# Five-phase graph network: layer norm, gather, segment mean, node and edge matmuls

A Trainium2 kernel in raw Bass, and a series of changes to it. Each change is traced through the code, then its result is given.

The kernel normalises node features, then runs five phases that each gather source features per edge, sum them per destination block, scale by inverse degree and multiply by weights. Edges come in groups of 1024 through the four-slot buffer `ring`; each of `STEPS` steps pairs one group with one 128-node block, and the tensor engine multiplies a one-hot matrix built by the vector engine with the slot into one of two `sum_ps` banks. The vector engine adds each result into `hz`, and in phase 0 into `side` too, and turns of seven blocks are then scaled, transposed through `zT_ps`, multiplied into `out_ps` and finished. SP loads edge attributes and stores tables, GpSimd gathers and clears sums, and the scalar engine stages indices and copies transposes. Counting semaphores order all of it: `s_mm` counts steps, `s_in` landed groups, `s_add` added steps, and `free_i` holds the `s_mm` count at which a slot may be refilled.

## The inputs

The reference program's inputs, by name, type and shape:

~~~text
x: float32 [12500, 64]
src: int32 [200000]
dst: int32 [200000]
edge_attr_64: float32 [200000, 64]
L0_gnn_w_self1: float32 [64, 64]
L0_gnn_w_nei1: float32 [64, 64]
L0_gnn_b1: float32 [64]
L0_gnn_w_self2: float32 [64, 64]
L0_gnn_w_nei2: float32 [64, 64]
L0_gnn_b2: float32 [64]
L0_gnn_w_self3: float32 [64, 64]
L0_gnn_w_nei3: float32 [64, 64]
L0_gnn_b3: float32 [64]
L1_gnn_W1: float32 [192, 64]
L1_gnn_b1: float32 [64]
L1_gnn_W2: float32 [192, 64]
L1_gnn_b2: float32 [64]
~~~

## The kernel

This version passes the check below.

~~~python
from contextlib import ExitStack
import concourse.bass as bass
from concourse import mybir
P = 128
ALU = mybir.AluOpType
ACT = mybir.ActivationFunctionType
F32 = mybir.dt.float32
I32 = mybir.dt.int32
U32 = mybir.dt.uint32
AX_X = mybir.AxisListType.X
EPS = 1e-5
U = 8
RING = 4
TB = 7
PHASES = 5
def gnn_stack(nc, x, src, dst, edge_attr, L0_w_self1, L0_w_nei1, L0_b1, L0_w_self2, L0_w_nei2,
              L0_b2, L0_w_self3, L0_w_nei3, L0_b3, L1_W1, L1_b1, L1_W2, L1_b2, out):
    N, F = x.shape
    E, = src.shape
    GE = P * U
    GROUPS = -(-E // GE)
    FULL = E // GE
    TAIL_P = (E - FULL * GE) // U
    BLOCKS = -(-N // P)
    TAIL_N = N - (BLOCKS - 1) * P
    STEPS = GROUPS + BLOCKS
    TURNS = BLOCKS // TB
    ROUNDS = GROUPS // RING
    GW = F + F + 4
    SIDE = F + 1
    assert FULL + 1 == GROUPS and (E - FULL * GE) % U == 0 and GROUPS % RING == 0
    assert BLOCKS % (2 * TB) == 0 and STEPS % 2 == 0 and P < GROUPS <= 2 * P and F == 64
    G2 = GROUPS - P
    HALF = BLOCKS // 2
    src_full = src[0:FULL * GE].rearrange("(g q) -> g q", q=GE)
    dst_full = dst[0:FULL * GE].rearrange("(g q) -> g q", q=GE)
    src_tail = src[FULL * GE:E].rearrange("(g q) -> g q", g=1)
    dst_tail = dst[FULL * GE:E].rearrange("(g q) -> g q", g=1)
    ea_rows = edge_attr.rearrange("(p u) f -> p u f", u=U)
    table = [nc.dram_tensor(f"node_table{ph}", (BLOCKS * P, F), F32, kind="Internal").ap()
             for ph in range(PHASES)]
    table_blocks = [t.rearrange("(b p) f -> p b f", p=P) for t in table]
    with ExitStack() as ctx:
        def sb(name, shape, dt=F32):
            return ctx.enter_context(nc.sbuf_tensor(name, shape, dt))
        def ps(name, shape):
            return ctx.enter_context(nc.psum_tensor(name, shape, F32))
        def sem(name):
            return ctx.enter_context(nc.semaphore(name))
        hz = sb("hz", [P, BLOCKS + 1, 2 * F])
        hz_flat = hz[:, :, :].rearrange("p b f -> p (b f)")
        side = sb("side", [P, BLOCKS + 1, SIDE])
        side_flat = side[:, :, :].rearrange("p b f -> p (b f)")
        res = sb("res", [P, BLOCKS, F])
        edge_term = [side, sb("edge_term1", [P, BLOCKS, F])]
        inv_deg = sb("inv_deg", [P, BLOCKS])
        ring = sb("ring", [P, RING, U, GW])
        ring_flat = ring[:, :, :, :].rearrange("p r u w -> p (r u w)")
        onehot = sb("onehot", [P, 2, U, P])
        src_i = sb("src_i", [P, GROUPS * U], I32)
        dst_f = sb("dst_f", [P, GROUPS * U])
        stage = sb("stage", [P, RING, U], I32)
        zT = sb("zT", [P, 2, TB * P])
        raw = edge_term[1][:, 0:2 * 2 * GE // F, :].rearrange("p b f -> p (b f)").bitcast(
            I32).rearrange("p (a c q) -> p a c q", a=2, c=2)
        raw_f = hz_flat[:, 0:2 * 2 * GE].rearrange("p (a c q) -> p a c q", a=2, c=2)
        zs = sb("zs", [P, 2, TB, 2 * F])
        ident = sb("ident", [P, P])
        ones = sb("ones", [P, P])
        zeros = sb("zeros", [P, F])
        iota_q = sb("iota_q", [P, P])
        iota_k = sb("iota_k", [P, STEPS])
        iota_g = sb("iota_g", [P, 2])
        block_base = sb("block_base", [P, BLOCKS + 1])
        last_block = sb("last_block", [P, 2], I32)
        stair = sb("stair", [P, 2])
        past = sb("past", [P, 2, STEPS])
        t_f = sb("t_f", [1, STEPS])
        t_i = sb("t_i", [1, STEPS], I32)
        slot_i = sb("slot_i", [1, STEPS], I32)
        slot_off = sb("slot_off", [1, STEPS], I32)
        d_f = sb("d_f", [1, STEPS])
        d_i = sb("d_i", [1, STEPS], I32)
        last_f = sb("last_f", [P, 2])
        free_i = sb("free_i", [1, GROUPS + RING], I32)
        w_node = sb("w_node", [P, PHASES, F])
        w_edge = sb("w_edge", [F, 2, F])
        b_row = sb("b_row", [1, PHASES, F])
        bias = sb("bias", [P, PHASES, F])
        mean = sb("mean", [P, BLOCKS])
        rstd = sb("rstd", [P, BLOCKS])
        eps = sb("eps", [P, 1])
        ring_cols = U * GW
        zT_ps = ps("zT_ps", [P, 2, 1024])
        out_ps = ps("out_ps", [P, 2, 512])
        sum_ps = ps("sum_ps", [P, 2, 512])
        s_raw = sem("raw_loaded")
        s_x = sem("x_loaded")
        s_x2 = sem("x_second_half_loaded")
        s_eps = sem("eps_set")
        s_lb = sem("last_block_ready")
        s_side = sem("side_added")
        s_pre = sem("node_with_bias")
        s_w = sem("weights_loaded")
        s_pad = sem("padding_set")
        s_const = sem("constants_set")
        s_id0 = sem("ident_cleared")
        s_rawf = sem("raw_as_float")
        s_rT = sem("raw_transposed")
        s_rTc = sem("raw_transposed_copied")
        s_stair = sem("stair_ready")
        s_past = sem("past_ready")
        s_tps = sem("step_table_in_psum")
        s_tab = sem("tables_ready")
        s_bps = sem("bias_in_psum")
        s_bias = sem("bias_ready")
        s_v = sem("vector_chain")
        s_ctr = sem("ln_centred")
        s_sq = sem("ln_squared")
        s_var = sem("ln_variance")
        s_std = sem("ln_std")
        s_h = sem("features_ready")
        s_tw = [sem(f"table{ph}_written") for ph in range(PHASES)]
        s_staged = sem("indices_staged")
        s_land = [sem(f"slot{r}_gathered") for r in range(RING)]
        s_ea = [sem(f"slot{r}_edge_attr") for r in range(RING)]
        s_in = sem("groups_in")
        s_zeros = sem("zeros_set")
        s_go = sem("group_gathers_begun")
        s_hot = sem("onehot_ready")
        s_mm = sem("step_multiplied")
        s_add = sem("step_added")
        s_zero = sem("sums_zeroed")
        s_invdeg = sem("inv_deg_ready")
        s_scaled = sem("sums_scaled")
        s_hc = sem("features_copied")
        s_es = sem("edge_sums_scaled")
        s_zt = sem("z_transposed")
        s_ztc = sem("z_transposed_copied")
        s_nm = sem("node_multiplied")
        s_fin = sem("node_finished")
        s_et = sem("edge_transposed")
        s_etc = sem("edge_transposed_copied")
        s_em = sem("edge_multiplied")
        s_ef = sem("edge_term_ready")
        s_out = sem("out_written")
        idx_ps = zT_ps[:, :, :].rearrange("p b (u g) -> p (b u) g", g=256)
        ZEROED = [4, 4 + TURNS, 4 + 2 * TURNS, 6 + 2 * TURNS, 6 + 3 * TURNS]
        WPARTS = 2 * 3 + 2 * 2 + PHASES
        def halves(t, c, f0, f1):
            return t[:, c * HALF:(c + 1) * HALF, f0:f1]
        def turn_blocks(t, j, f0, f1):
            return t[:, bass.ds(j * TB, TB), f0:f1]
        def over_features(col, n, f=F):
            return col.unsqueeze(2).to_broadcast([P, n, f])
        block = ctx.enter_context(nc.Block())
        @block.sync
        def _(sp):
            sp.wait_ge(s_pad, 3)
            for a, (full, tail) in enumerate(((src_full, src_tail), (dst_full, dst_tail))):
                sp.dma_start(raw[:, a, 0, :], full[0:P, :]).then_inc(s_raw, 16)
                sp.dma_start(raw[0:G2 - 1, a, 1, :], full[P:FULL, :]).then_inc(s_raw, 16)
                sp.dma_start(raw[G2 - 1:G2, a, 1, 0:TAIL_P * U], tail).then_inc(s_raw, 16)
            sp.dma_start(halves(res, 0, 0, F),
                         x[0:HALF * P, :].rearrange("(b p) f -> p b f", p=P)).then_inc(s_x, 16)
            sp.dma_start(res[:, HALF:BLOCKS - 1, :],
                         x[HALF * P:(BLOCKS - 1) * P, :].rearrange("(b p) f -> p b f", p=P)
                         ).then_inc(s_x2, 16)
            sp.dma_start(res[0:TAIL_N, BLOCKS - 1, :], x[(BLOCKS - 1) * P:N, :]).then_inc(s_x2, 16)
            for ph, (ws, wn) in enumerate(((L0_w_self1, L0_w_nei1), (L0_w_self2, L0_w_nei2),
                                           (L0_w_self3, L0_w_nei3))):
                sp.dma_start(w_node[0:F, ph, :], ws).then_inc(s_w, 16)
                sp.dma_start(w_node[F:2 * F, ph, :], wn).then_inc(s_w, 16)
            for n, w in enumerate((L1_W1, L1_W2)):
                sp.dma_start(w_node[:, 3 + n, :], w[0:2 * F, :]).then_inc(s_w, 16)
                sp.dma_start(w_edge[:, n, :], w[2 * F:3 * F, :]).then_inc(s_w, 16)
            for ph, b in enumerate((L0_b1, L0_b2, L0_b3, L1_b1, L1_b2)):
                sp.dma_start(b_row[0:1, ph, :], b.rearrange("(a f) -> a f", a=1)).then_inc(s_w, 16)
            def store_halves(ph, n_before):
                for c in range(2):
                    sp.wait_ge(s_h, n_before + c + 1)
                    sp.dma_start(halves(table_blocks[ph], c, 0, F), halves(hz, c, 0, F)
                                 ).then_inc(s_tw[ph], 16)
            def store_turns(ph, dest):
                with sp.Fori(0, TURNS) as j:
                    sp.wait_ge(s_fin, TURNS * ph + j + 1)
                    sp.dma_start(turn_blocks(dest, j, 0, F), turn_blocks(hz, j, 0, F)
                                 ).then_inc(s_tw[ph + 1], 16)
            store_halves(0, 0)
            def load_edge_attr(i, r, parts):
                freed = sp.value_load(free_i[0:1, bass.ds(i * RING + r, 1)], min_val=1,
                                      max_val=STEPS + 1)
                sp.wait_ge(s_mm, freed)
                sp.dma_start(ring[0:parts, r, :, F:2 * F],
                             ea_rows[bass.ds((i * RING + r) * P, parts), :, :]).then_inc(s_ea[r], 16)
            sp.wait_ge(s_tab, 1)
            sp.wait_ge(s_const, 2)
            with sp.Fori(0, ROUNDS - 1) as i:
                for r in range(RING):
                    load_edge_attr(i, r, P)
            for r in range(RING):
                load_edge_attr(ROUNDS - 1, r, P if r < RING - 1 else TAIL_P)
            store_turns(0, table_blocks[1])
            store_turns(1, table_blocks[2])
            store_halves(3, 2)
            store_turns(3, table_blocks[4])
            def store_out(j, nb):
                sp.wait_ge(s_fin, TURNS * (PHASES - 1) + j + 1)
                sp.dma_start(out[bass.ds(j * TB * P, nb * P), :].rearrange("(b p) f -> p b f", p=P),
                             res[:, bass.ds(j * TB, nb), :]).then_inc(s_out, 16)
            with sp.Fori(0, TURNS - 1) as j:
                store_out(j, TB)
            store_out(TURNS - 1, TB - 1)
            sp.dma_start(out[(BLOCKS - 1) * P:N, :], res[0:TAIL_N, BLOCKS - 1, :]).then_inc(s_out, 16)
            sp.wait_ge(s_out, 16 * (TURNS + 1))
        @block.gpsimd
        def _(pool):
            pool.memset(ident[:, :], 0.0).then_inc(s_id0, 1)
            pool.wait_ge(s_id0, 1)
            pool.affine_select(out=ident[:, :], in_=ident[:, :], compare_op=ALU.not_equal, fill=1.0,
                               base=0, pattern=[[-1, P]], channel_multiplier=1).then_inc(s_const, 1)
            pool.memset(zeros[:, :], 0.0).then_inc(s_zeros, 1)
            pool.wait_ge(s_zeros, 1)
            pool.memset(ring[:, :, :, :], 1.0).then_inc(s_const, 1)
            for t, pattern, cm in ((iota_k, [[1, STEPS]], 0), (iota_g, [[P, 2]], 1),
                                   (iota_q, [[1, P]], 0), (block_base, [[P, BLOCKS + 1]], 0)):
                pool.iota(t[:, :], pattern=pattern, base=0, channel_multiplier=cm,
                          allow_small_or_imprecise_dtypes=True).then_inc(s_const, 1)
            pool.memset(hz[:, BLOCKS, F:2 * F], 0.0).then_inc(s_zero, 1)
            pool.memset(side[:, :, :], 0.0).then_inc(s_zero, 1)
            def zero_halves(n_before):
                for c in range(2):
                    pool.wait_ge(s_h, n_before + c + 1)
                    pool.memset(halves(hz, c, F, 2 * F), 0.0).then_inc(s_zero, 1)
            def gather_group(ph, i, r):
                pool.wait_ge(s_staged, GROUPS * ph + i * RING + r + 1)
                freed = pool.value_load(free_i[0:1, bass.ds(i * RING + r, 1)], min_val=1,
                                        max_val=STEPS + 1)
                pool.wait_ge(s_mm, freed + STEPS * ph)
                pool.sem_inc(s_go, 1)
                for u in range(U):
                    pool.indirect_dma_start(
                        ring[:, r, u, 0:F], None, table[ph],
                        bass.IndirectOffsetOnAxis(ap=stage[:, r, u:u + 1].bitcast(U32), axis=0)
                    ).then_inc(s_land[r], 16)
            def copy_features(ph, j, b, warm):
                if warm:
                    pool.wait_ge(s_zt, TURNS * ph + j - 1)
                pool.tensor_copy(zs[:, b, :, 0:F], turn_blocks(hz, j, 0, F)).then_inc(s_hc, 1)
            def zero_sums(ph, j):
                pool.wait_ge(s_scaled, TURNS * ph + j + 1)
                pool.tensor_copy(turn_blocks(hz, j, F, 2 * F),
                                 zeros[:, :].unsqueeze(1).to_broadcast([P, TB, F])
                                 ).then_inc(s_zero, 1)
            zero_halves(0)
            for ph in range(PHASES):
                if ph == 0:
                    pool.wait_ge(s_tab, 1)
                    pool.wait_ge(s_const, 2)
                pool.wait_ge(s_tw[ph], 16 * (2 if ph in (0, 3) else TURNS))
                with pool.Fori(0, ROUNDS) as i:
                    for r in range(RING):
                        gather_group(ph, i, r)
                pool.wait_ge(s_add, STEPS * (ph + 1) + 2)
                for b in range(2):
                    copy_features(ph, b, b, False)
                    if ph not in (2, 4):
                        zero_sums(ph, b)
                with pool.Fori(1, TURNS // 2) as i:
                    for b in range(2):
                        copy_features(ph, i * 2 + b, b, True)
                        if ph not in (2, 4):
                            zero_sums(ph, i * 2 + b)
                if ph == 2:
                    zero_halves(2)
        @block.scalar
        def _(act):
            def ln_act(n_before):
                for c in range(2):
                    act.wait_ge(s_ctr, n_before + c + 1)
                    act.activation(halves(hz, c, F, 2 * F), halves(hz, c, 0, F), ACT.Square
                                   ).then_inc(s_sq, 1)
                for c in range(2):
                    act.wait_ge(s_var, n_before + c + 1)
                    act.activation(rstd[:, c * HALF:(c + 1) * HALF], rstd[:, c * HALF:(c + 1) * HALF],
                                   ACT.Sqrt, bias=eps[:, :], scale=1.0 / F).then_inc(s_std, 1)
            def stage_indices(ph, i, r):
                act.copy(stage[:, r, :], src_i[:, bass.ds((i * RING + r) * U, U)]
                         ).then_inc(s_staged, 1)
            def pass_on(ph, i, r):
                act.wait_ge(s_land[r], 16 * U * (ROUNDS * ph) + 16 * U * i + 16 * U)
                if ph == 0:
                    act.wait_ge(s_ea[r], 16 * i + 16)
                act.sem_inc(s_in, 1)
            def copy_transposed(ph, j, b, warm):
                act.wait_ge(s_zt, TURNS * ph + j + 1)
                if warm:
                    act.wait_ge(s_nm, TURNS * ph + j - 1)
                act.copy(zT[:, b, :], zT_ps[:, b, 0:TB * P]).then_inc(s_ztc, 1)
            act.wait_ge(s_eps, 1)
            ln_act(0)
            act.wait_ge(s_rTc, 2)
            for ph in range(PHASES):
                for r in range(RING):
                    stage_indices(ph, 0, r)
                if ph == 1:
                    def copy_edge(j, b, warm):
                        act.wait_ge(s_et, j + 1)
                        if warm:
                            act.wait_ge(s_em, j - 1)
                        act.copy(zT[0:F, b, :], zT_ps[0:F, b, 0:TB * P]).then_inc(s_etc, 1)
                    for b in range(2):
                        copy_edge(b, b, False)
                    with act.Fori(1, TURNS // 2) as i:
                        for b in range(2):
                            copy_edge(i * 2 + b, b, True)
                with act.Fori(1, ROUNDS) as i:
                    for r in range(RING):
                        pass_on(ph, i - 1, r)
                        stage_indices(ph, i, r)
                for r in range(RING):
                    pass_on(ph, ROUNDS - 1, r)
                for b in range(2):
                    copy_transposed(ph, b, b, False)
                with act.Fori(1, TURNS // 2) as i:
                    for b in range(2):
                        copy_transposed(ph, i * 2 + b, b, True)
                if ph == 2:
                    ln_act(2)
        @block.vector
        def _(dve):
            chained = [0]
            def link(ins):
                chained[0] += 1
                ins.then_inc(s_v, 1)
                dve.wait_ge(s_v, chained[0])
            PAD0 = (G2 - 1) // 32 * 32
            dve.memset(raw[PAD0:G2, 0, 1, :], 0).then_inc(s_pad, 1)
            dve.memset(raw[PAD0:G2, 1, 1, :], -1).then_inc(s_pad, 1)
            dve.memset(res[:, BLOCKS - 1, :], 0.0).then_inc(s_pad, 1)
            dve.memset(eps[:, :], EPS).then_inc(s_eps, 1)
            link(dve.memset(ones[:, :], 1.0))
            link(dve.memset(free_i[:, :], 1))
            def ln_centre(c):
                m = mean[:, c * HALF:(c + 1) * HALF]
                link(dve.tensor_reduce(m, halves(res, c, 0, F), AX_X, ALU.add))
                link(dve.tensor_scalar(m, m, -1.0 / F, None, ALU.mult))
                dve.tensor_tensor(halves(hz, c, 0, F), halves(res, c, 0, F),
                                  over_features(m, HALF), ALU.add).then_inc(s_ctr, 1)
            def ln_rest(n_before):
                for c in range(2):
                    dve.wait_ge(s_sq, n_before + c + 1)
                    dve.tensor_reduce(rstd[:, c * HALF:(c + 1) * HALF], halves(hz, c, F, 2 * F), AX_X,
                                      ALU.add).then_inc(s_var, 1)
                for c in range(2):
                    r = rstd[:, c * HALF:(c + 1) * HALF]
                    dve.wait_ge(s_std, n_before + c + 1)
                    link(dve.reciprocal(r, r))
                    dve.scalar_tensor_tensor(halves(hz, c, 0, F), halves(hz, c, 0, F), 0.0,
                                             over_features(r, HALF), ALU.max, ALU.mult
                                             ).then_inc(s_h, 1)
            dve.wait_ge(s_raw, 6 * 16)
            for c, n in enumerate((P, G2)):
                dve.tensor_copy(raw_f[0:n, :, c, :], raw[0:n, :, c, :]).then_inc(s_rawf, 1)
                dve.tensor_scalar(last_block[0:n, c:c + 1], raw[0:n, 1, c, GE - 1:GE],
                                  P.bit_length() - 1, None, ALU.arith_shift_right
                                  ).then_inc(s_lb, 1)
            dve.wait_ge(s_const, 6)
            dve.wait_ge(s_lb, 2)
            for c, n in enumerate((P, G2)):
                link(dve.tensor_copy(last_f[0:n, c:c + 1], last_block[0:n, c:c + 1]))
                dve.tensor_tensor(stair[0:n, c:c + 1], last_f[0:n, c:c + 1], iota_g[0:n, c:c + 1],
                                  ALU.add).then_inc(s_stair, 1)
            dve.wait_ge(s_stair, 2)
            for c, n in enumerate((P, G2)):
                dve.tensor_scalar(past[0:n, c, :], iota_k[0:n, :], stair[0:n, c:c + 1], None,
                                  ALU.is_gt).then_inc(s_past, 1)
            dve.wait_ge(s_tps, 1)
            link(dve.tensor_copy(t_f[:, :], sum_ps[0:1, 0, 0:STEPS]))
            link(dve.tensor_copy(t_i[:, :], t_f[:, :]))
            link(dve.tensor_scalar(slot_i[:, :], t_i[:, :], RING - 1, None, ALU.bitwise_and))
            link(dve.tensor_scalar(slot_off[:, :], slot_i[:, :], float(ring_cols), None, ALU.mult))
            link(dve.tensor_tensor(d_f[:, :], iota_k[0:1, :], t_f[:, :], ALU.subtract))
            link(dve.tensor_copy(d_i[:, :], d_f[:, :]))
            link(dve.tensor_scalar(free_i[:, RING:RING + GROUPS], sum_ps[0:1, 1, 0:GROUPS], 2.0, None,
                                   ALU.add))
            for a, t in enumerate((src_i, dst_f)):
                dve.wait_ge(s_rT, a + 1)
                dve.tensor_copy(t[:, :].rearrange("p (g u) -> p u g", u=U),
                                idx_ps[:, :, 0:GROUPS]).then_inc(s_rTc, 1)
            dve.wait_ge(s_rTc, 2)
            dve.engine_nop().then_inc(s_tab, 1)
            dve.wait_ge(s_x, 16)
            ln_centre(0)
            dve.wait_ge(s_x2, 32)
            ln_centre(1)
            ln_rest(0)
            dve.wait_ge(s_bps, 1)
            dve.tensor_copy(bias[:, :, :].rearrange("p a f -> p (a f)"), out_ps[:, 0, 0:PHASES * F]
                            ).then_inc(s_bias, 1)
            dve.wait_ge(s_bias, 1)
            def make_onehot(ph, k, b, warm):
                t = dve.value_load(t_i[0:1, bass.ds(k, 1)], min_val=0, max_val=GROUPS - 1)
                d = dve.value_load(d_i[0:1, bass.ds(k, 1)], min_val=0, max_val=BLOCKS)
                if warm:
                    dve.wait_ge(s_mm, STEPS * ph + k)
                dve.scalar_tensor_tensor(
                    onehot[:, b, :, :],
                    iota_q[:, :].unsqueeze(1).to_broadcast([P, U, P]),
                    block_base[:, bass.ds(d, 1)],
                    dst_f[:, bass.ds(t * U, U)].unsqueeze(2).to_broadcast([P, U, P]),
                    ALU.add, ALU.is_equal).then_inc(s_hot, 1)
            def add_step(ph, k, b):
                d = dve.value_load(d_i[0:1, bass.ds(k, 1)], min_val=0, max_val=BLOCKS)
                dve.wait_ge(s_mm, STEPS * ph + k + 2)
                dve.wait_ge(s_add, STEPS * ph + k + 2)
                o = hz_flat[:, bass.ds(d * 2 * F + F, F)]
                if ph == 0:
                    s = side_flat[:, bass.ds(d * SIDE, SIDE)]
                    dve.tensor_tensor(s, s, sum_ps[:, b, F:F + SIDE], ALU.add).then_inc(s_side, 1)
                    dve.wait_ge(s_side, k + 1)
                dve.tensor_tensor(o, o, sum_ps[:, b, 0:F], ALU.add).then_inc(s_add, 1)
            def scale(ph, j, b, warm):
                if warm:
                    dve.wait_ge(s_zt, TURNS * ph + j - 1)
                dve.tensor_tensor(zs[:, b, :, F:2 * F], turn_blocks(hz, j, F, 2 * F),
                                  over_features(inv_deg[:, bass.ds(j * TB, TB)], TB), ALU.mult
                                  ).then_inc(s_scaled, 1)
            def finish(ph, j, b):
                dve.wait_ge(s_nm, TURNS * ph + j + 1)
                h = turn_blocks(hz, j, 0, F)
                y = out_ps[:, b, 0:TB * F].rearrange("p (b f) -> p b f", f=F)
                if ph < 3:
                    term = bias[:, ph, :].unsqueeze(1).to_broadcast([P, TB, F])
                else:
                    term = turn_blocks(edge_term[ph - 3], j, 0, F)
                dve.tensor_tensor(h, y, term, ALU.add).then_inc(s_pre, 1)
                dve.wait_ge(s_pre, TURNS * ph + j + 1)
                if ph == 2:
                    r = turn_blocks(res, j, 0, F)
                    dve.tensor_tensor(r, r, h, ALU.add).then_inc(s_fin, 1)
                elif ph == 4:
                    r = turn_blocks(res, j, 0, F)
                    dve.scalar_tensor_tensor(r, h, 0.0, r, ALU.max, ALU.add).then_inc(s_fin, 1)
                else:
                    dve.tensor_scalar(h, h, 0.0, None, ALU.max).then_inc(s_fin, 1)
            def scale_edge(j, b, warm):
                if warm:
                    dve.wait_ge(s_et, j - 1)
                dve.tensor_tensor(zs[:, b, :, 0:F], turn_blocks(side, j, 0, F),
                                  over_features(inv_deg[:, bass.ds(j * TB, TB)], TB), ALU.mult
                                  ).then_inc(s_es, 1)
            def finish_edge(j):
                dve.wait_ge(s_em, j + 1)
                for n in range(2):
                    ins = dve.tensor_tensor(
                        turn_blocks(edge_term[n], j, 0, F),
                        out_ps[:, n, 0:TB * F].rearrange("p (b f) -> p b f", f=F),
                        bias[:, 3 + n, :].unsqueeze(1).to_broadcast([P, TB, F]), ALU.add)
                ins.then_inc(s_ef, 1)
            for ph in range(PHASES):
                if ph == 1:
                    dve.engine_nop().then_inc(s_ef, 1)
                    for b in range(2):
                        scale_edge(b, b, False)
                    with dve.Fori(0, TURNS // 2 - 1) as i:
                        for b in range(2):
                            scale_edge(i * 2 + b + 2, b, True)
                            finish_edge(i * 2 + b)
                    for b in range(2):
                        finish_edge(TURNS - 2 + b)
                dve.wait_ge(s_zero, ZEROED[ph])
                if ph == 0:
                    dve.engine_nop().then_inc(s_add, 2)
                make_onehot(ph, 0, 0, False)
                with dve.Fori(0, STEPS // 2 - 1) as i:
                    for b in range(2):
                        make_onehot(ph, i * 2 + b + 1, 1 - b, True)
                        add_step(ph, i * 2 + b, b)
                make_onehot(ph, STEPS - 1, 1, True)
                for b in range(2):
                    add_step(ph, STEPS - 2 + b, b)
                dve.wait_ge(s_add, STEPS * (ph + 1) + 2)
                if ph == 0:
                    link(dve.tensor_scalar(inv_deg[:, :], side[:, 0:BLOCKS, F], 1.0, None, ALU.max))
                    link(dve.reciprocal(inv_deg[:, :], inv_deg[:, :]))
                for b in range(2):
                    scale(ph, b, b, False)
                with dve.Fori(0, TURNS // 2 - 1) as i:
                    for b in range(2):
                        scale(ph, i * 2 + b + 2, b, True)
                        finish(ph, i * 2 + b, b)
                for b in range(2):
                    finish(ph, TURNS - 2 + b, b)
                if ph == 2:
                    dve.wait_ge(s_fin, TURNS * 3)
                    for c in range(2):
                        ln_centre(c)
                    ln_rest(2)
        @block.tensor
        def _(pe):
            pe.wait_ge(s_const, 6)
            pe.wait_ge(s_past, 2)
            for c, n in enumerate((P, G2)):
                pe.matmul(sum_ps[0:1, 1, c * P:c * P + n], stair[0:n, c:c + 1], ident[0:n, 0:n],
                          start=True, stop=True)
            for c, n in enumerate((P, G2 - 1)):
                last = pe.matmul(sum_ps[0:1, 0, 0:STEPS], ones[0:n, 0:1], past[0:n, c, :],
                                 start=c == 0, stop=c == 1)
            last.then_inc(s_tps, 1)
            pe.wait_ge(s_rawf, 2)
            for a in range(2):
                if a:
                    pe.wait_ge(s_rTc, a)
                for c, n in enumerate((P, G2)):
                    for u in range(U):
                        last = pe.transpose(
                            idx_ps[:, u, c * P:c * P + n],
                            raw_f[0:n, a, c, :].rearrange("g (p u) -> g u p", u=U)[:, u, :],
                            ident[0:n, 0:n])
                last.then_inc(s_rT, 1)
            pe.wait_ge(s_w, 16 * WPARTS)
            pe.matmul(out_ps[:, 0, 0:PHASES * F], ones[0:1, :],
                      b_row[:, :, :].rearrange("a b f -> a (b f)"), start=True, stop=True
                      ).then_inc(s_bps, 1)
            pe.wait_ge(s_tab, 1)
            pe.sem_inc(s_mm, 1)
            def multiply_step(ph, k, b):
                t = pe.value_load(t_i[0:1, bass.ds(k, 1)], min_val=0, max_val=GROUPS - 1)
                slot = pe.value_load(slot_off[0:1, bass.ds(k, 1)], min_val=0,
                                     max_val=(RING - 1) * ring_cols)
                pe.wait_ge(s_in, t + GROUPS * ph + 1)
                pe.wait_ge(s_hot, STEPS * ph + k + 1)
                pe.wait_ge(s_add, STEPS * ph + k + 1)
                w = F + SIDE if ph == 0 else F
                for u in range(U):
                    last = pe.matmul(sum_ps[:, b, 0:w], onehot[:, b, u, :],
                                     ring_flat[:, bass.ds(slot + u * GW, w)],
                                     start=u == 0, stop=u == U - 1)
                last.then_inc(s_mm, 1)
            def transpose_turn(ph, j, b):
                pe.wait_ge(s_scaled, TURNS * ph + j + 1)
                pe.wait_ge(s_hc, TURNS * ph + j + 1)
                for n in range(TB):
                    last = pe.transpose(zT_ps[:, b, n * P:(n + 1) * P], zs[:, b, n, :], ident[:, :])
                last.then_inc(s_zt, 1)
            def multiply_turn(ph, j, b, warm):
                pe.wait_ge(s_ztc, TURNS * ph + j + 1)
                if warm:
                    pe.wait_ge(s_fin, TURNS * ph + j - 1)
                for n in range(TB):
                    last = pe.matmul(out_ps[:, b, n * F:(n + 1) * F], zT[:, b, n * P:(n + 1) * P],
                                     w_node[:, ph, :], start=True, stop=True)
                last.then_inc(s_nm, 1)
            def transpose_edge(j, b):
                pe.wait_ge(s_es, j + 1)
                for n in range(TB):
                    last = pe.transpose(zT_ps[:, b, n * P:(n + 1) * P], zs[:, b, n, :], ident[:, :])
                last.then_inc(s_et, 1)
            def multiply_edge(j, b):
                pe.wait_ge(s_etc, j + 1)
                pe.wait_ge(s_ef, j + 1)
                for n in range(2 * TB):
                    t, w = n % TB, n // TB
                    last = pe.matmul(out_ps[:, w, t * F:(t + 1) * F], zT[0:F, b, t * P:(t + 1) * P],
                                     w_edge[:, w, :], start=True, stop=True)
                last.then_inc(s_em, 1)
            for ph in range(PHASES):
                if ph == 1:
                    for b in range(2):
                        transpose_edge(b, b)
                    with pe.Fori(0, TURNS // 2 - 1) as i:
                        for b in range(2):
                            multiply_edge(i * 2 + b, b)
                            transpose_edge(i * 2 + b + 2, b)
                    for b in range(2):
                        multiply_edge(TURNS - 2 + b, b)
                with pe.Fori(0, STEPS // 2) as i:
                    for b in range(2):
                        multiply_step(ph, i * 2 + b, b)
                for b in range(2):
                    transpose_turn(ph, b, b)
                for b in range(2):
                    multiply_turn(ph, b, b, False)
                    transpose_turn(ph, b + 2, b)
                with pe.Fori(1, TURNS // 2 - 1) as i:
                    for b in range(2):
                        multiply_turn(ph, i * 2 + b, b, True)
                        transpose_turn(ph, i * 2 + b + 2, b)
                for b in range(2):
                    multiply_turn(ph, TURNS - 2 + b, b, True)
_INS = ['x', 'src', 'dst', 'edge_attr_64', 'L0_gnn_w_self1', 'L0_gnn_w_nei1', 'L0_gnn_b1',
        'L0_gnn_w_self2', 'L0_gnn_w_nei2', 'L0_gnn_b2', 'L0_gnn_w_self3', 'L0_gnn_w_nei3',
        'L0_gnn_b3', 'L1_gnn_W1', 'L1_gnn_b1', 'L1_gnn_W2', 'L1_gnn_b2']
def kernel(**inputs):
    import numpy as _np
    import concourse.bacc as _bacc
    from concourse import mybir as _mybir
    from concourse.bass_utils import run_bass_kernel_spmd as _run
    nc = _bacc.Bacc("TRN2", target_bir_lowering=False, num_devices=1)
    arrays, args = {}, []
    for name in _INS:
        a = _np.ascontiguousarray(inputs[name])
        arrays[f"in_{name}"] = a
        args.append(nc.dram_tensor(f"in_{name}", a.shape, _mybir.dt.from_np(a.dtype),
                                   kind="ExternalInput").ap())
    out = nc.dram_tensor("out_nodes", inputs['x'].shape, F32, kind="ExternalOutput").ap()
    gnn_stack(nc, *args, out)
    r = _run(nc, [arrays], core_ids=[0])
    return r.results[0]["out_nodes"]
~~~

## The check

Each version is built for the chip and then run in the instruction-level simulator with its race detector on. The run must end, and the outputs must be finite and agree with the reference within bounds. A version can fail by a data race (a PSUM bank conflict among them), a semaphore race, a deadlock, NaN or inf, wrong values, a read of memory that it has not written, or a refusal by the build. The simulator fills memory that was never written with NaN and refuses most reads of bytes that still belong to an earlier tile.

## Change 1, to the kernel above

This one passes the check and is taken as given; some later changes start from it.

~~~diff
--- before.py
+++ after.py
@@ -188,8 +188,8 @@
                                  ).then_inc(s_tw[ph + 1], 16)
             store_halves(0, 0)
             def load_edge_attr(i, r, parts):
-                freed = sp.value_load(free_i[0:1, bass.ds(i * RING + r, 1)], min_val=1,
-                                      max_val=STEPS + 1)
+                freed = sp.value_load(free_i[0:1, bass.ds(i * RING + r, 1)], min_val=0,
+                                      max_val=STEPS)
                 sp.wait_ge(s_mm, freed)
                 sp.dma_start(ring[0:parts, r, :, F:2 * F],
                              ea_rows[bass.ds((i * RING + r) * P, parts), :, :]).then_inc(s_ea[r], 16)
@@ -234,8 +234,8 @@
                     pool.memset(halves(hz, c, F, 2 * F), 0.0).then_inc(s_zero, 1)
             def gather_group(ph, i, r):
                 pool.wait_ge(s_staged, GROUPS * ph + i * RING + r + 1)
-                freed = pool.value_load(free_i[0:1, bass.ds(i * RING + r, 1)], min_val=1,
-                                        max_val=STEPS + 1)
+                freed = pool.value_load(free_i[0:1, bass.ds(i * RING + r, 1)], min_val=0,
+                                        max_val=STEPS)
                 pool.wait_ge(s_mm, freed + STEPS * ph)
                 pool.sem_inc(s_go, 1)
                 for u in range(U):
@@ -340,7 +340,7 @@
             dve.memset(res[:, BLOCKS - 1, :], 0.0).then_inc(s_pad, 1)
             dve.memset(eps[:, :], EPS).then_inc(s_eps, 1)
             link(dve.memset(ones[:, :], 1.0))
-            link(dve.memset(free_i[:, :], 1))
+            link(dve.memset(free_i[:, :], 0))
             def ln_centre(c):
                 m = mean[:, c * HALF:(c + 1) * HALF]
                 link(dve.tensor_reduce(m, halves(res, c, 0, F), AX_X, ALU.add))
@@ -382,7 +382,7 @@
             link(dve.tensor_scalar(slot_off[:, :], slot_i[:, :], float(ring_cols), None, ALU.mult))
             link(dve.tensor_tensor(d_f[:, :], iota_k[0:1, :], t_f[:, :], ALU.subtract))
             link(dve.tensor_copy(d_i[:, :], d_f[:, :]))
-            link(dve.tensor_scalar(free_i[:, RING:RING + GROUPS], sum_ps[0:1, 1, 0:GROUPS], 2.0, None,
+            link(dve.tensor_scalar(free_i[:, RING:RING + GROUPS], sum_ps[0:1, 1, 0:GROUPS], 1.0, None,
                                    ALU.add))
             for a, t in enumerate((src_i, dst_f)):
                 dve.wait_ge(s_rT, a + 1)
@@ -403,7 +403,7 @@
                 t = dve.value_load(t_i[0:1, bass.ds(k, 1)], min_val=0, max_val=GROUPS - 1)
                 d = dve.value_load(d_i[0:1, bass.ds(k, 1)], min_val=0, max_val=BLOCKS)
                 if warm:
-                    dve.wait_ge(s_mm, STEPS * ph + k)
+                    dve.wait_ge(s_mm, STEPS * ph + k - 1)
                 dve.scalar_tensor_tensor(
                     onehot[:, b, :, :],
                     iota_q[:, :].unsqueeze(1).to_broadcast([P, U, P]),
@@ -412,7 +412,7 @@
                     ALU.add, ALU.is_equal).then_inc(s_hot, 1)
             def add_step(ph, k, b):
                 d = dve.value_load(d_i[0:1, bass.ds(k, 1)], min_val=0, max_val=BLOCKS)
-                dve.wait_ge(s_mm, STEPS * ph + k + 2)
+                dve.wait_ge(s_mm, STEPS * ph + k + 1)
                 dve.wait_ge(s_add, STEPS * ph + k + 2)
                 o = hz_flat[:, bass.ds(d * 2 * F + F, F)]
                 if ph == 0:
@@ -460,7 +460,6 @@
                 ins.then_inc(s_ef, 1)
             for ph in range(PHASES):
                 if ph == 1:
-                    dve.engine_nop().then_inc(s_ef, 1)
                     for b in range(2):
                         scale_edge(b, b, False)
                     with dve.Fori(0, TURNS // 2 - 1) as i:
@@ -524,7 +523,6 @@
                       b_row[:, :, :].rearrange("a b f -> a (b f)"), start=True, stop=True
                       ).then_inc(s_bps, 1)
             pe.wait_ge(s_tab, 1)
-            pe.sem_inc(s_mm, 1)
             def multiply_step(ph, k, b):
                 t = pe.value_load(t_i[0:1, bass.ds(k, 1)], min_val=0, max_val=GROUPS - 1)
                 slot = pe.value_load(slot_off[0:1, bass.ds(k, 1)], min_val=0,
@@ -559,7 +557,7 @@
                 last.then_inc(s_et, 1)
             def multiply_edge(j, b):
                 pe.wait_ge(s_etc, j + 1)
-                pe.wait_ge(s_ef, j + 1)
+                pe.wait_ge(s_ef, j)
                 for n in range(2 * TB):
                     t, w = n % TB, n // TB
                     last = pe.matmul(out_ps[:, w, t * F:(t + 1) * F], zT[0:F, b, t * P:(t + 1) * P],
~~~

## Change 2, on top of change 1

~~~diff
--- before.py
+++ after.py
@@ -67,7 +67,6 @@
         zs = sb("zs", [P, 2, TB, 2 * F])
         ident = sb("ident", [P, P])
         ones = sb("ones", [P, P])
-        zeros = sb("zeros", [P, F])
         iota_q = sb("iota_q", [P, P])
         iota_k = sb("iota_k", [P, STEPS])
         iota_g = sb("iota_g", [P, 2])
@@ -125,8 +124,6 @@
         s_land = [sem(f"slot{r}_gathered") for r in range(RING)]
         s_ea = [sem(f"slot{r}_edge_attr") for r in range(RING)]
         s_in = sem("groups_in")
-        s_zeros = sem("zeros_set")
-        s_go = sem("group_gathers_begun")
         s_hot = sem("onehot_ready")
         s_mm = sem("step_multiplied")
         s_add = sem("step_added")
@@ -219,8 +216,6 @@
             pool.wait_ge(s_id0, 1)
             pool.affine_select(out=ident[:, :], in_=ident[:, :], compare_op=ALU.not_equal, fill=1.0,
                                base=0, pattern=[[-1, P]], channel_multiplier=1).then_inc(s_const, 1)
-            pool.memset(zeros[:, :], 0.0).then_inc(s_zeros, 1)
-            pool.wait_ge(s_zeros, 1)
             pool.memset(ring[:, :, :, :], 1.0).then_inc(s_const, 1)
             for t, pattern, cm in ((iota_k, [[1, STEPS]], 0), (iota_g, [[P, 2]], 1),
                                    (iota_q, [[1, P]], 0), (block_base, [[P, BLOCKS + 1]], 0)):
@@ -237,7 +232,6 @@
                 freed = pool.value_load(free_i[0:1, bass.ds(i * RING + r, 1)], min_val=0,
                                         max_val=STEPS)
                 pool.wait_ge(s_mm, freed + STEPS * ph)
-                pool.sem_inc(s_go, 1)
                 for u in range(U):
                     pool.indirect_dma_start(
                         ring[:, r, u, 0:F], None, table[ph],
@@ -249,9 +243,7 @@
                 pool.tensor_copy(zs[:, b, :, 0:F], turn_blocks(hz, j, 0, F)).then_inc(s_hc, 1)
             def zero_sums(ph, j):
                 pool.wait_ge(s_scaled, TURNS * ph + j + 1)
-                pool.tensor_copy(turn_blocks(hz, j, F, 2 * F),
-                                 zeros[:, :].unsqueeze(1).to_broadcast([P, TB, F])
-                                 ).then_inc(s_zero, 1)
+                pool.memset(turn_blocks(hz, j, F, 2 * F), 0.0).then_inc(s_zero, 1)
             zero_halves(0)
             for ph in range(PHASES):
                 if ph == 0:
@@ -518,6 +510,14 @@
                             raw_f[0:n, a, c, :].rearrange("g (p u) -> g u p", u=U)[:, u, :],
                             ident[0:n, 0:n])
                 last.then_inc(s_rT, 1)
+            pe.wait_ge(s_past, 2)
+            for c, n in enumerate((P, G2)):
+                pe.matmul(sum_ps[0:1, 1, c * P:c * P + n], stair[0:n, c:c + 1], ident[0:n, 0:n],
+                          start=True, stop=True)
+            for c, n in enumerate((P, G2 - 1)):
+                last = pe.matmul(sum_ps[0:1, 0, 0:STEPS], ones[0:n, 0:1], past[0:n, c, :],
+                                 start=c == 0, stop=c == 1)
+            last.then_inc(s_tps, 1)
             pe.wait_ge(s_w, 16 * WPARTS)
             pe.matmul(out_ps[:, 0, 0:PHASES * F], ones[0:1, :],
                       b_row[:, :, :].rearrange("a b f -> a (b f)"), start=True, stop=True
@@ -553,7 +553,8 @@
             def transpose_edge(j, b):
                 pe.wait_ge(s_es, j + 1)
                 for n in range(TB):
-                    last = pe.transpose(zT_ps[:, b, n * P:(n + 1) * P], zs[:, b, n, :], ident[:, :])
+                    last = pe.transpose(zT_ps[0:F, b, n * P:(n + 1) * P], zs[:, b, n, 0:F],
+                                        ident[:, :])
                 last.then_inc(s_et, 1)
             def multiply_edge(j, b):
                 pe.wait_ge(s_etc, j + 1)
~~~

The change drops `zeros`, `s_zeros` and `s_go`, clears sums by `memset`, issues the step-table matmuls a second time, and transposes only `F` columns in `transpose_edge`. Two things are to be checked: whether the vector engine's reads of `sum_ps` for `t_f` and `free_i` finish before the second matmuls write it, and whether `transpose_edge` writes all of `zT_ps` that `copy_edge` reads.

The vector engine reads `sum_ps` for `t_f` and for `free_i` inside `link`, which waits on `s_v` for each instruction's completion. Only after both does it issue the first copy of `idx_ps`, which raises `s_rTc` to 1. The tensor engine executes `pe.wait_ge(s_rTc, a)` with a = 1 before the second set of index transposes, and the repeated matmuls follow those. Both reads are over before they write. Steps 0 and 1 later overwrite the columns that `add_step` reads with `start=u == 0`, and `s_tps` at 2 still satisfies its only wait, at 1.

`transpose_edge` takes `zs[:, b, n, 0:F]`, 128 partitions by 64 columns, which `scale_edge` has filled. It writes `zT_ps[0:F, b, n * P:(n + 1) * P]` for n from 0 to 6: 64 partitions and 896 columns. `copy_edge` reads `zT_ps[0:F, b, 0:TB * P]`, the same 64 by 896, after `s_et`. Nothing unwritten is read.

`pool.memset(turn_blocks(hz, j, F, 2 * F), 0.0)` keeps the wait on `s_scaled` and the single increment of `s_zero`, so the `ZEROED` counts hold.

Verdict: it passes the check.

Result: the version passed the check.

## Change 3, on top of change 1

~~~diff
--- before.py
+++ after.py
@@ -523,6 +523,7 @@
                       b_row[:, :, :].rearrange("a b f -> a (b f)"), start=True, stop=True
                       ).then_inc(s_bps, 1)
             pe.wait_ge(s_tab, 1)
+            pe.sem_inc(s_mm, 1)
             def multiply_step(ph, k, b):
                 t = pe.value_load(t_i[0:1, bass.ds(k, 1)], min_val=0, max_val=GROUPS - 1)
                 slot = pe.value_load(slot_off[0:1, bass.ds(k, 1)], min_val=0,
~~~

The change adds one increment of `s_mm` on the tensor engine after its wait on `s_tab`, leaving all thresholds and `free_i` values as they are. Two things are to be checked: whether `s_mm` at `STEPS * ph + k + 1` in `add_step` means that step `k` has written `sum_ps`, and whether `gather_group` writes a `ring` slot only after its last reading step has finished.

`s_mm` rises once per step and now once more at `pe.sem_inc(s_mm, 1)`, before any step. A value of `STEPS * ph + k + 1` therefore covers steps up to k - 1 only. In phase 0 with k = 0, `add_step` waits for `s_mm` at 1, which the added line supplies alone, and for `s_add` at 2, which `dve.engine_nop().then_inc(s_add, 2)` supplies.

It then reads `sum_ps[:, b, F:F + SIDE]`, columns 64 to 128 on all 128 partitions. So far that bank holds just the step table, written to `sum_ps[0:1, 0, 0:STEPS]` on partition 0. Step 0 still waits for `s_in` at 1, behind eight gathers of group 0, and the read is not held for it. Partitions 1 to 127 are read unwritten.

`gather_group` loads `stair` + 1, which the raised counter reaches when step `stair` has not completed, so a slot may be overwritten under its reader. Its first refill, group 4, comes later: it needs `s_staged` at 5, behind `pass_on` of group 0, while `add_step` for step 0 waits for no gather. `load_edge_attr` loads the same values without that wait and may refill a slot early too, but it writes nothing into `sum_ps`, so the read finds the bank unwritten in any case.

Verdict: it reads memory that it has not written, or goes out of bounds.

Result: the version read memory that it had not written, or went out of bounds.

~~~text
RuntimeError: Attempt to read data for psum tensor sum_ps (id: 3) accessed memory that's partially uninitialized
~~~

## Change 4, to the kernel above

~~~diff
--- before.py
+++ after.py
@@ -382,7 +382,7 @@
             link(dve.tensor_scalar(slot_off[:, :], slot_i[:, :], float(ring_cols), None, ALU.mult))
             link(dve.tensor_tensor(d_f[:, :], iota_k[0:1, :], t_f[:, :], ALU.subtract))
             link(dve.tensor_copy(d_i[:, :], d_f[:, :]))
-            link(dve.tensor_scalar(free_i[:, RING:RING + GROUPS], sum_ps[0:1, 1, 0:GROUPS], 2.0, None,
+            link(dve.tensor_scalar(free_i[:, RING:RING + GROUPS], sum_ps[0:1, 1, 0:GROUPS], 1.0, None,
                                    ALU.add))
             for a, t in enumerate((src_i, dst_f)):
                 dve.wait_ge(s_rT, a + 1)
~~~

The change lowers from 2.0 to 1.0 the constant added to the `sum_ps` row when `free_i` is filled from entry `RING` on. Two things are to be checked: whether every `free_i` value stays within the `value_load` bounds of 1 and `STEPS + 1`, and whether `s_mm` at the loaded value means that the last step reading the `ring` slot has finished.

`free_i` is set to 1 by its memset, and entry `RING + g` becomes `stair` + 1, with `stair` the last block of group g plus g, never below 0. The last entry read belongs to group `GROUPS - 5` and is no more than `STEPS - 5`. All values stay within 1 and `STEPS + 1`.

`s_mm` begins at 1 from `pe.sem_inc(s_mm, 1)`, so a wait for `stair` + 1 covers `stair` completed steps, numbered 0 to `stair` - 1. Step `stair`, the slot's last reader, is left out. Where group 0 ends in block 0, `stair` is 0 and the loaded value is 1, which the initial increment meets alone.

`load_edge_attr` for i = 1, r = 0 then issues group 4's rows into `ring[0:parts, r, :, F:2 * F]` with no step awaited. Only a completed step, through `s_in` and `pass_on`, would show that group 0's load had raised `s_ea[0]` to 16. The Trainium skill's page "DMA: Bandwidth & Descriptors" states that a later descriptor on one ring may finish writing before an earlier one. Two unordered DMAs write the same bytes of slot 0.

Verdict: it fails with a data race.

Result: the version failed with a data race.

~~~text
RaceCondition: Single-core race (core 0)
WRITE(ring) without proper synchronization with prior op WRITE(ring) that updates slot0_edge_attr to 16, but this WRITE only waited on slot0_edge_attr >= 0. Both are SDMA packets (numbered per (queue, engine) ring, over the whole run, in the order their producers registered them): prior is packets on HWDGE queue of SP (qSPDynamicHW) engines 0,1,2,3,4,5,6,7,8,9,10,11,12,13,14,15 (#25 on engine 0); current is packets on HWDGE queue of SP (qSPDynamicHW) engines 0,1,2,3,4,5,6,7,8,9,10,11,12,13,14,15 (#29 on engine 0): same ring (engine 0), but no packet from #25 up to (not including) #29 carries D [cut]
[cut]
~~~
